# A change to a kernel

A Trainium2 kernel in raw Bass. Each change is traced through the code before it is run; then its result is given, and at the end why.

## The inputs

From the reference program:

~~~python
kernel_name = 'mk_decoder_preln_d1_seqx_r8_4a897d'
~~~

The reference program's inputs, by name, type and shape:

~~~text
x: float32 [32, 64, 512]
ctx_4096: float32 [32, 64, 512]
mask_1x1xSxS2_ff0: float32 [1, 1, 64, 64]
L0_attn_wq: float32 [512, 512]
L0_attn_wk: float32 [512, 128]
L0_attn_wv: float32 [512, 128]
L0_attn_wo: float32 [512, 512]
L0_xattn_Wq: float32 [4096, 512]
L0_xattn_Wk: float32 [1024, 512]
L0_xattn_Wv: float32 [1024, 512]
L0_xattn_Wo: float32 [512, 4096]
L0_xattn_q_norm_w: float32 [128]
L0_xattn_k_norm_w: float32 [128]
L0_ffn_gate_w: float32 [512, 8]
L0_ffn_up_w: float32 [512, 1024]
L0_ffn_down_w: float32 [1024, 512]
L0_ffn_fc1_w: float32 [512, 256]
L0_ffn_fc2_w: float32 [256, 512]
L0_ffn_expert_w: float32 [256, 256]
L0_ffn_ln_gamma: float32 [512]
L0_ffn_ln_beta: float32 [512]
~~~

## The kernel

This version passes the check below. Parts that the changes do not touch are left out, as marked.

~~~python
from contextlib import ExitStack
import numpy as np
import concourse.bass as bass
from concourse import mybir
F32 = mybir.dt.float32
FR = mybir.dt.float32r
BF16 = mybir.dt.bfloat16
ALU = mybir.AluOpType
ACT = mybir.ActivationFunctionType
AX_X = mybir.AxisListType.X
P = 128
D = 512
KC = D // P
SEQ = 64
BATCH = 32
HALVES = 2
HALF = BATCH * SEQ // HALVES
NT = HALF // P
NSEQ = HALF // SEQ
NG = 8
REP = 4
# ... lines 22 to 27 left out
COLS = 512
UNITS1 = NSEQ * 2
# ... lines 30 to 36 stand in the diff
URING = 6
SRING = 3
W_KV, W_Q, W_O, W_OT = 0, 1024, 3072, 5120
W_H = 4096
PIECES = [(W_KV, 512), (W_KV + 512, 512), (W_Q, 1024), (W_Q + 1024, 1024), (W_O, 1024), (W_O + 1024, 1024)]
# ... lines 42 to 52 stand in the diff
           "*ln6 *ln7 *ctx6 *ctx7 " + SELF_END)
LAST = FFN + " latt3 up30 up31 up32 up33"
def numbered(names, first):
    return {name.strip("*"): first + n for n, name in enumerate(names.split())
            if name[0] == "*" or name in SELF_END.split()}
def ffn_numbered(names):
# ... lines 59 to 64 stand in the diff
    def __init__(self, sem, n0, n1, n2, n3, by=1):
        self.sem, self.n0, self.n1, self.n2, self.n3, self.by = sem, n0, n1, n2, n3, by
class Place:
    def __init__(self, stage, half, turn=None):
        self.stage, self.half, self.turn = stage, half, turn
    def at(self, c, k):
        value = c.n0 + k
        if self.stage > 1:
            value += c.n1
        if self.stage > 2:
            value += NG * c.n2
        value = self.half * (c.by * (c.n1 + NG * c.n2 + c.n3)) + c.by * value
        if self.stage == 2 and c.n2:
            value = self.turn * (c.by * c.n2) + value
        return value
    def piece(self, n):
        first = self.half * N_PIECES + (0, 6, 6 + 6 * NG)[self.stage - 1] + n
        return first, (self.turn * 6 + first if self.stage == 2 else first)
    def slot(self, n):
        return self.piece(n)[0] % SRING
    def landed(self, n):
        loads = 16 * (self.piece(n)[0] // SRING + 1)
        return self.turn * (16 * 6 // SRING) + loads if self.stage == 2 else loads
def decoder_block(nc, x_in, ctx_in, mask_in, w_self, w_cross, qn_in, kn_in, w_ffn,
                  f1g_in, expt_in, fc2_in, gamma_in, beta_in, out):
    with ExitStack() as stack:
        def sb(name, shape, dt=F32):
            return stack.enter_context(nc.sbuf_tensor(name, shape, dt))
        def bank(name):
            return stack.enter_context(nc.psum_tensor(name, [P, COLS], F32))
        credited = []
        def count(name, n0, n1, n2, n3, by=1):
            c = Count(stack.enter_context(nc.semaphore(name)), n0, n1, n2, n3, by)
            if n0:
                credited.append(c)
            return c
        x = sb("x", [P, NT, D])
        xn_hi, xn_lo = sb("xn_hi", [P, KC, HALF], FR), sb("xn_lo", [P, KC, HALF], FR)
        cx_hi, cx_lo = sb("cx_hi", [P, KC, HALF], FR), sb("cx_lo", [P, KC, HALF], FR)
        dn_hi = cx_hi[:].rearrange("p k t -> p (k t)")
        dn_lo = cx_lo[:].rearrange("p k t -> p (k t)")
        w_hi, w_lo = sb("w_hi", [P, 6144], FR), sb("w_lo", [P, 6144], FR)
# ... lines 107 to 115 stand in the diff
        w23_hi, w23_lo = sb("w23_hi", [P, 2, D], FR), sb("w23_lo", [P, 2, D], FR)
        f1g_hi, f1g_lo = sb("f1g_hi", [P, KC, LAT + NE], FR), sb("f1g_lo", [P, KC, LAT + NE], FR)
# ... lines 118 to 128 stand in the diff
        gsel = sb("gsel", [P, NG])
        mhalf = sb("mhalf", [P, 16])
        bn = sb("bn", [P, NT, 6])
# ... lines 132 to 137 left out
        q1t = qb[:].rearrange("p (b l r q) -> p b l r q", l=2, r=REP, q=SEQ // 2)
# ... lines 139 to 156 left out
        ht_lo = w_lo[:, W_H:W_H + 2048].rearrange("p (f t) -> p f t", f=INNER // P)
        acc = [bank("acc0"), bank("acc1")]
# ... lines 159 to 167 stand in the diff
        gaps_clear = count("gaps_clear", 0, 1, 0, 0)
        const_ld, const_made, wqk_made, w23_rdy, w23_hi_done, w23_lo_done, f1g_hi_done, f1g_lo_done = (
            count(n, 0, 0, 0, 0) for n in ("const_ld", "const_made", "wqk_made", "w23_rdy", "w23_hi_done",
# ... lines 171 to 177 left out
        w_lo_done = stack.enter_context(nc.semaphore("w_lo_done"))
        zone_clear = count("zone_clear", 0, 0, 0, 0)
        acc_rdy = count("acc_rdy", 1, ACC1, TURN, ACC3)
        acc_free = [count(f"acc_free{i}", 1, ACC1 // 2, TURN // 2, ACC3 // 2) for i in range(2)]
        ctx_hi_done = count("ctx_hi_done", 0, NT, 0, 0)
        ln_bn, ln_aggr, ln_veps, ln_rstd, ln_xn, ln_hi_done = (
            count(n, 0, 2 * NT, 0, NT) for n in ("ln_bn", "ln_aggr", "ln_veps", "ln_rstd", "ln_xn", "ln_hi_done"))
        q_sum = count("q_sum", 2, 0, NT, 0)
        k_sum = count("k_sum", 2, 0, CHUNKS, 0)
# ... lines 187 to 193 stand in the diff
        sc_rdy, s_add, s_max, s_sub, s_exp, s_sum, s_rec, s_nrm, pt_rdy, pt_done = (
            count(n, 1, UNITS1, CHUNKS, 0) for n in ("sc_rdy", "s_add", "s_max", "s_sub", "s_exp", "s_sum",
                                                     "s_rec", "s_nrm", "pt_rdy", "pt_done"))
        ot_hi_done = count("ot_hi_done", 0, NT, CHUNKS, 0)
        ot_lo_done = count("ot_lo_done", 2, NT, CHUNKS, 0)
        ot_hi_half, ot_lo_half = (count(n, 0, 0, 0, CHUNKS - 1) for n in ("ot_hi_half", "ot_lo_half"))
        y_rdy = count("y_rdy", 1, NT, NT, NT)
        y_free = count("y_free", 2, NT, NT, NT)
        hsq_done, ht_hi_done, ht_lo_done = (
            count(n, 0, 0, 0, 4 * CHUNKS) for n in ("hsq_done", "ht_hi_done", "ht_lo_done"))
        latt_hi_done = count("latt_hi_done", 0, 0, 0, CHUNKS)
        top_done, route_done, y_bn, y_aggr, y_ve, y_rs, xb_done, x_out = (
            count(n, 0, 0, 0, NT) for n in ("top_done", "route_done", "y_bn", "y_aggr", "y_ve", "y_rs",
# ... lines 207 to 219 stand in the diff
                return (w_hi, w_lo)[part][:, at:at + width], width
            if n in (3, 4, 5, 7):
# ... lines 222 to 225 left out
        def evacuated(eng, at, n):
            eng.wait_ge(acc_free[n % 2].sem, at(acc_free[n % 2], n // 2 + 1))
        def tile_of(a, i):
            return a[:, :, i * P:(i + 1) * P]
        def carry_wait_dve():
            nc.vector.memset(scrap[:, 0:1], 0.0)
        def blocks(columns):
            return columns[:].rearrange("p (k t) -> p k t", k=4)
        def by_sequence(columns):
            return columns.rearrange("p (b h q) -> p b h q", b=2, h=REP)
        def by_head(columns):
            return columns.rearrange("p (h b q) -> p b h q", b=2, h=REP)
        def spread(small, count_, width):
# ... lines 239 to 246 stand in the diff
        def _(sp):
            def load_constants():
                sp.dma_start(qrow, qn_in.rearrange("d o -> o d").to_broadcast([P, HD2])).then_inc(const_ld.sem, 16)
# ... lines 250 to 258 left out
                sp.dma_start(beta[:], beta_in.to_broadcast([P, D])).then_inc(const_ld.sem, 16)
            def load_piece(place, source, n):
                first, number = place.piece(n)
                if first >= SRING:
                    sp.wait_ge(w_lo_done, number - SRING + 1)
                width = source.shape[-1]
                sp.dma_start(stage[:, place.slot(n), 0:width], source).then_inc(w_ld[place.slot(n)], 16)
# ... lines 266 to 334 left out
        def _(pe):
# ... lines 336 to 342 left out
            def pieces_split(place, last):
                pe.wait_ge(w_hi_done, place.piece(last)[1] + 1)
                pe.wait_ge(w_lo_done, place.piece(last)[1] + 1)
            def transpose_tile(at, n, source):
                to = acc_bank(at, n)
                for k in range(4):
                    ins = nc.tensor.transpose(to[:, k * P:(k + 1) * P], source[:, k * P:(k + 1) * P], ident[:])
                ins.then_inc(acc_rdy.sem, 1)
# ... lines 351 to 353 left out
            def project_kv(at, n, m, a_hi, a_lo):
                to = acc_bank(at, n)
                for t in range(2):
                    i = 2 * m + t
                    for k in range(KC):
                        w = slice(W_KV + k * 256, W_KV + (k + 1) * 256)
                        ins = split_mm(to[:, t * 256:(t + 1) * 256],
                                       a_hi[:, k, i * P:(i + 1) * P], a_lo[:, k, i * P:(i + 1) * P],
# ... lines 362 to 376 stand in the diff
                    pe.wait_ge(ot_hi_done.sem, at(ot_hi_done, made))
                    pe.wait_ge(ot_lo_done.sem, at(ot_lo_done, made))
                    pe.wait_ge(y_free.sem, at(y_free, free))
                hi, lo = (blocks(o[:, i % 2, :]) for o in (ot_hi, ot_lo))
                w = slice(W_O + h * D, W_O + (h + 1) * D)
                ins = split_mm(to[:], hi[:, h], lo[:, h], w_hi[:, w], w_lo[:, w], h == 0, h == REP - 1)
                if h == REP - 1:
                    ins.then_inc(y_rdy.sem, 1)
            def project_out(at, i, made):
                for h in range(REP):
                    project_part(at, i, made, h, y[i % 2], i - 1)
# ... lines 388 to 398 left out
            def project_chunk_q(place, k):
                if k % CHUNKS == 0:
                    pieces_split(place, 6 * (k // CHUNKS) + 3)
                for t in range(2):
                    i = 2 * (k % CHUNKS) + t
                    to = acc_bank(*use(place, k, C_Q + t))
# ... lines 405 to 416 left out
            def self_kv(half, m):
                at = Place(1, half).at
                to = proj_bank(half, f"kv{m}")
# ... lines 420 to 429 left out
                ins.then_inc(proj_rdy.sem, 1)
            def self_query_part(half, n, k):
                at = Place(1, half).at
                s, r = n // REP, n % REP
                if n == 0 and k % 2 == 0:
                    pieces_split(Place(1, half), 2 + k // 2)
                if r == 0 and k == 0:
                    for i in range(4 * s, 4 * s + 4):
                        evacuated(pe, at, A1[half][f"ln{i}"])
# ... lines 439 to 444 stand in the diff
                w = slice(W_Q + k * D + r * P, W_Q + k * D + (r + 1) * P)
                ins = split_mm(to[:], w_hi[:, w], w_lo[:, w],
# ... lines 447 to 453 stand in the diff
            def transpose_ctx(half, i):
# ... lines 455 to 496 left out
            def self_attention(half):
                place = Place(1, half)
                at = place.at
                def transpose_keys(m):
                    pe.wait_ge(proj_out.sem, at(proj_out, PROJ[half][f"kv{2 * m + 1}"] + 1))
                    to = acc_bank(at, A1[half][f"kt{m}"])
                    for k in range(4):
                        ins = nc.tensor.transpose(to[:, k * P:(k + 1) * P], kv[:, 4 * m + k, 0:P], ident[:])
                    ins.then_inc(acc_rdy.sem, 1)
# ... lines 506 to 508 left out
                    pe.wait_ge(w23_lo_done.sem, 2)
# ... lines 510 to 533 stand in the diff
                        to = ot1[32 * k:32 * (k + 1)].rearrange("p (b r l q) -> p b l r q", b=2, r=REP, l=2)
                        ins = nc.tensor.matmul(to[:, b % 2, l], vbd[:, b % 4, k, :],
                                               probt[:, u % 2, k * P:(k + 1) * P], start=True, stop=True)
# ... lines 537 to 540 left out
                self_queries(half, 5)
# ... lines 542 to 590 stand in the diff
                pe.wait_ge(qt_done.sem, at(qt_done, k + 1))
                pe.wait_ge(sib_done.sem, at(sib_done, k + 1))
                pe.wait_ge(s_add.sem, at(s_add, k))
                pe.wait_ge(ot_lo_done.sem, at(ot_lo_done, max(k - 1, 0) if after is None else after))
                for t in range(2):
                    for j in range(4):
                        for i in range(4):
                            rows = slice(32 * i, 32 * (i + 1))
# ... lines 599 to 604 left out
                ins.then_inc(sc_rdy.sem, 1)
            def transpose_probs2(at, k, tile):
                pe.wait_ge(s_nrm.sem, at(s_nrm, k + 1))
                pe.wait_ge(y_free.sem, at(y_free, tile + 1))
                for n in range(4):
                    ins = nc.tensor.transpose(y[0][:, n * P:(n + 1) * P], prob[:, k % PRING, n * P:(n + 1) * P],
                                              ident[:])
                ins.then_inc(pt_rdy.sem, 1)
            def values2(place, k, scored):
# ... lines 614 to 617 left out
                for t in range(2):
                    for b in range(2):
                        rows = slice(b * SEQ, (b + 1) * SEQ)
# ... lines 621 to 640 left out
            def last_turn_and_ffn(half):
# ... lines 642 to 644 left out
                def up(q, m):
# ... lines 646 to 650 left out
                    to = acc_bank(at, A3[half][f"up{q}{m}"])
# ... lines 652 to 657 left out
                def latent(q):
                    for t in range(2):
                        to = acc_bank(at, A3[half][f"lat{q}{t}"])
# ... lines 661 to 666 left out
                def transpose_latent(q):
                    for t in range(2):
                        evacuated(pe, at, A3[half][f"lat{q}{t}"])
                    to = acc_bank(at, A3[half][f"latt{q}"])
# ... lines 671 to 760 left out
        def _(act):
            def split_piece(place, n):
                act.wait_ge(w_ld[place.slot(n)], place.landed(n))
                target, width = piece_target(place.stage, n, 0)
                nc.scalar.copy(target, stage[:, place.slot(n), 0:width]).then_inc(w_hi_done, 1)
            def transposed_hi(at, n, target, done):
                act.wait_ge(acc_rdy.sem, at(acc_rdy, n + 1))
                nc.scalar.copy(target, blocks(acc[n % 2])).then_inc(done.sem, 1)
            def exps(at, u, buffer):
                act.wait_ge(s_sub.sem, at(s_sub, u + 1))
                nc.scalar.activation(prob[:, buffer, :], prob[:, buffer, :], ACT.Exp).then_inc(s_exp.sem, 1)
            def unit_exps(at, u):
                act.wait_ge(s_sub.sem, at(s_sub, u + 1))
                pr = seen(u, u % URING)
# ... lines 775 to 781 stand in the diff
                at, n = use(place, k, C_KV)
                act.wait_ge(acc_rdy.sem, at(acc_rdy, n + 1))
# ... lines 784 to 787 left out
                nc.scalar.activation(ksq[:, k % 2], whole[:, :, 0:P], ACT.Square).then_inc(acc_free[n % 2].sem, 1)
            def queries(place, k, t):
                at, n = use(place, k, C_Q + t)
                act.wait_ge(acc_rdy.sem, at(acc_rdy, n + 1))
# ... lines 792 to 795 left out
                nc.scalar.activation(qsq[:, t], blocks(acc[n % 2]), ACT.Square).then_inc(acc_free[n % 2].sem, 1)
# ... lines 797 to 800 left out
            def self_kv(half, m):
                at, n = Place(1, half).at, PROJ[half][f"kv{m}"]
                act.wait_ge(proj_rdy.sem, at(proj_rdy, n + 1))
                nc.scalar.copy(kv[:, 2 * m:2 * m + 2, :], quad[:, n % 4].rearrange("p (t c) -> p t c", t=2)
                               ).then_inc(proj_out.sem, 1)
            def self_queries(half, q):
                at = Place(1, half).at
                s, r = q // REP, q % REP
                if s == 0:
# ... lines 810 to 815 stand in the diff
                    source, done = acc[n % 2][:], acc_free[n % 2]
                nc.scalar.mul(q1t[:, s * 8:(s + 1) * 8, :, r, :],
                              source.rearrange("p (b l q) -> p b l q", b=8, l=2), HD1 ** -0.5).then_inc(done.sem, 1)
# ... lines 819 to 853 left out
            def second_projections():
# ... lines 855 to 861 left out
                act.wait_ge(x_out.sem, Place(3, 0).at(x_out, NT))
# ... lines 863 to 875 left out
                self_kv(1, 3)
# ... lines 877 to 887 stand in the diff
                        act.wait_ge(proj_out.sem, at(proj_out, PROJ[half]["kv3"] + 1))
                    if b >= 4:
                        act.wait_ge(pv_done.sem, at(pv_done, 2 * b - 6))
                    rows = slice((b % 2) * SEQ, (b % 2 + 1) * SEQ)
                    values = kv[rows, b // 2, P:2 * P].rearrange("p (i g d) -> p g i d", i=4, g=2)
                    for g2 in range(2):
                        ins = nc.scalar.copy(own_block(b % 4, g2), values[:, g2])
# ... lines 895 to 947 stand in the diff
                sibling_keys(first.at, 0)
                queries(first, 1, 1)
# ... lines 950 to 963 left out
            def evacuate_probs2(at, k):
                act.wait_ge(pt_rdy.sem, at(pt_rdy, k + 1))
                nc.scalar.copy(probt[:, k % 2, :], y[0][:]).then_inc(pt_done.sem, 1)
# ... lines 967 to 1094 left out
        def _(dve):
            def rest(target, whole, high):
                return nc.vector.tensor_tensor(target, whole, high.bitcast(F32), ALU.subtract)
# ... lines 1098 to 1141 left out
            def row_max(at, u, buffer):
                dve.wait_ge(s_add.sem, at(s_add, u + 1))
                nc.vector.tensor_reduce(pmax[:, buffer, :], prob[:, buffer, :].rearrange("p (g k) -> p g k", g=8),
                                        AX_X, ALU.max).then_inc(s_max.sem, 1)
            def sums(at, u, buffer):
                dve.wait_ge(s_exp.sem, at(s_exp, u + 1))
                nc.vector.tensor_reduce(psum_[:, buffer, :], prob[:, buffer, :].rearrange("p (g k) -> p g k", g=8),
                                        AX_X, ALU.add).then_inc(s_sum.sem, 1)
                dve.wait_ge(s_sum.sem, at(s_sum, u + 1))
                nc.vector.reciprocal(prec[:, buffer, :], psum_[:, buffer, :]).then_inc(s_rec.sem, 1)
            def output_lo(at, i):
                dve.wait_ge(ot_hi_done.sem, at(ot_hi_done, i + 1))
                rest(by_head(ot_lo[:, i % 2, :]), by_sequence(ot1), by_head(ot_hi[:, i % 2, :])
                     ).then_inc(ot_lo_done.sem, 1)
            def update_x(at, i):
                dve.wait_ge(y_rdy.sem, at(y_rdy, i + 1))
                nc.vector.tensor_tensor(x[:, i % NT, :], y[i % 2][:], x[:, i % NT, :], ALU.add).then_inc(y_free.sem, 1)
            def constants():
                dve.wait_ge(const_ld.sem, 16 * N_CONST)
# ... lines 1161 to 1168 stand in the diff
                    dve.wait_ge(w23_hi_done.sem, l + 1)
                    rest(w23_lo[:, l, :], y[l][:], w23_hi[:, l, :]).then_inc(w23_lo_done.sem, 1)
# ... lines 1171 to 1226 left out
            def key_squares(place, k):
                before, n = use(place, k, C_KV)
                evacuated(dve, before, n)
                nc.vector.tensor_reduce(qkss[:, k % 2, 2 * REP:], ksq[:, k % 2], AX_X, ALU.add).then_inc(k_sum.sem, 1)
            def query_squares(place, k, t):
                before, n = use(place, k, C_Q + t)
# ... lines 1233 to 1240 left out
            def scale_chunk(at, k):
                dve.wait_ge(qk_rs.sem, at(qk_rs, k + 1))
                c = k % CHUNKS
                for t in range(2):
                    keys = kv[:, 2 * c + t, 0:P]
# ... lines 1246 to 1248 left out
                q = qraw[:, t:t + 2].rearrange("p t h d -> p (t h) d")
                nc.vector.tensor_tensor(q, q, spread(qkrs[:, k % 2, 0:2 * REP], 2 * REP, HD2), ALU.mult
# ... lines 1251 to 1265 stand in the diff
                                            ).then_inc(s_max.sem, 1)
                def unit_sums(u):
                    dve.wait_ge(s_exp.sem, at(s_exp, u + 1))
                    nc.vector.tensor_reduce(psum_[:, u % URING, :], seen(u, u % URING), AX_X, ALU.add
                                            ).then_inc(s_sum.sem, 1)
                    dve.wait_ge(s_sum.sem, at(s_sum, u + 1))
# ... lines 1272 to 1324 stand in the diff
                key_squares(first, 1)
                query_squares(first, 1, 0)
# ... lines 1327 to 1344 left out
            def weights_lo(place, n):
                dve.wait_ge(w_lo_done, place.piece(n)[1])
                dve.wait_ge(w_hi_done, place.piece(n)[1] + 1)
                high, width = piece_target(place.stage, n, 0)
                low, _ = piece_target(place.stage, n, 1)
                rest(low, stage[:, place.slot(n), 0:width], high).then_inc(w_lo_done, 1)
# ... lines 1351 to 1555 left out
        def _(pool):
            def split_piece(place, n):
                pool.wait_ge(w_hi_done, place.piece(n)[1] + 1)
                high, width = piece_target(place.stage, n, 0)
                low, _ = piece_target(place.stage, n, 1)
                nc.gpsimd.tensor_tensor(low, stage[:, place.slot(n), 0:width], high.bitcast(F32), ALU.subtract
# ... lines 1562 to 1567 stand in the diff
                c = slice(strip * 256, (strip + 1) * 256)
                ins = nc.gpsimd.tensor_tensor(low[:, c], stage[:, place.slot(n), c], high[:, c].bitcast(F32),
                                              ALU.subtract)
                if (strip + 1) * 256 == width:
                    ins.then_inc(w_lo_done, 1)
            def rsqrt(target, source, width):
                return nc.gpsimd.tensor_tensor(target, source, mhalf[:, 0:width], ALU.pow)
            def layernorm_rstd(at, first, i):
                pool.wait_ge(ln_veps.sem, at(ln_veps, first + i + 1))
                rsqrt(rstd[:, i:i + 1], veps[:, i:i + 1], 1).then_inc(ln_rstd.sem, 1)
# ... lines 1578 to 1582 left out
            def normalise_probs(at, u, buffer):
                pool.wait_ge(s_rec.sem, at(s_rec, u + 1))
                pr = prob[:, buffer, :].rearrange("p (g k) -> p g k", g=8)
                nc.gpsimd.tensor_tensor(pr, pr, spread(prec[:, buffer, :], 8, SEQ), ALU.mult).then_inc(s_nrm.sem, 1)
            def unit_subtract_max(at, u):
                pool.wait_ge(s_max.sem, at(s_max, u + 1))
                pr = seen(u, u % URING)
                nc.gpsimd.tensor_tensor(pr, pr, spread(pmax[:, u % URING, :], 8, pr.shape[-1]), ALU.subtract
                                        ).then_inc(s_sub.sem, 1)
            def unit_normalise(at, u):
                pool.wait_ge(s_rec.sem, at(s_rec, u + 1))
                pr = seen(u, u % URING)
                nc.gpsimd.tensor_tensor(pr, pr, spread(prec[:, u % URING, :], 8, pr.shape[-1]), ALU.mult
                                        ).then_inc(s_nrm.sem, 1)
# ... lines 1597 to 1634 left out
            def norm_rsqrt(at, k):
                pool.wait_ge(qk_ve.sem, at(qk_ve, k + 1))
                rsqrt(qkrs[:, k % 2, :], qkve[:, k % 2, :], 2 * REP + 2).then_inc(qk_rs.sem, 1)
            def self_attention(half):
# ... lines 1639 to 1649 left out
                pool.wait_ge(acc_rdy.sem, at(acc_rdy, A1[half]["ctx7"] + 1))
                nc.gpsimd.memset(prob[:, 0:URING, :].rearrange("p (r two) (g k) -> p two r g k", two=2, g=8)[:, 0, :, :, 32:],
                                 0.0).then_inc(gaps_clear.sem, 1)
                for p in range(-AHEAD, NSEQ):
# ... lines 1654 to 1673 stand in the diff
                norm_rsqrt(first.at, 1)
                layernorm_rstd(at, NT, 7)
# ... lines 1676 to 1678 left out
            def slot(place, k, next_group=True):
                at = place.at
                if k == 0:
                    pool.wait_ge(w_lo_done, place.piece(4)[1])
# ... lines 1683 to 1808 left out
~~~

## The check

Each version is built for the chip and then run in the instruction-level simulator with its race detector on. The run must end, and the outputs must be finite and agree with the reference within bounds. A version can fail by a data race, a semaphore race, a deadlock, NaN or inf, wrong values, a read of memory that it has not written, or a refusal by the build. The simulator fills memory that was never written with NaN and refuses most reads of bytes that still belong to an earlier tile.

## Change 1, to the kernel above

~~~diff
--- before.py
+++ after.py
@@ -30,7 +30,7 @@
 CHUNKS = NT // 2
 USES = 3
 TURN = USES * CHUNKS
-ACC1 = 3 * NT + 6
+ACC1 = 2 * NT + 4
 ACC3 = NT + 7 * CHUNKS
 AHEAD = 2
 PRING = 4
@@ -42,11 +42,9 @@
 N_PIECES = 6 + 6 * NG + 8
 N_CONST = 14
 C_KV, C_Q = 0, 1
-EARLY = {name: n for n, name in enumerate(
-    ["lx5", "lx6", (1, C_KV), (1, C_Q), (1, C_Q + 1), (2, C_KV), (2, C_Q), (2, C_Q + 1), "lx7"])}
 FFN = ("ln0 ln1 lat00 lat01 up00 ln2 ln3 up01 latt0 ln4 up02 ln5 up03 lat10 lat11 ln6 ln7 latt1 "
        "up10 up11 up12 up13 lat20 lat21 latt2 up20 up21 up22 up23 lat30 lat31")
-SELF_END = "kt0 q4 kt1 q5 q6 q7 lx0 lx1 lx2 lx3 lx4 ckv cq0 cq1"
+SELF_END = "kt0 q4 kt1 q5"
 FIRST = ("*ln0 *ln1 *ln2 *ln3 *ln4 *ln5 *ctx0 *ctx1 *ln6 *ln7 "
          "*ctx2 *ctx3 *ctx4 *ctx5 *ctx6 *ctx7 " + SELF_END)
 BETWEEN = (FFN + " *ln0 *ln1 latt3 up30 up31 up32 up33 *ln2 *ln3 *ln4 *ln5 *ctx0 *ctx1 *ctx2 *ctx3 *ctx4 *ctx5 "
@@ -59,6 +57,7 @@
     return {name: n for n, name in enumerate(names.split()) if name[0] != "*" and name not in SELF_END.split()}
 PROJ = [{name: n for n, name in enumerate(names.split())}
         for names in ("kv0 kv1 q0 q1 kv2 q2 kv3 q3", "kv0 kv1 q0 kv2 q1 q2 q3 kv3")]
+SOLO = {name: n for n, name in enumerate("q6 q7 lx0 lx1 lx2 lx3 lx4 lx5 lx6 lx7".split())}
 A1 = [numbered(FIRST, 0), numbered(BETWEEN, -ACC3)]
 A3 = [ffn_numbered(BETWEEN), ffn_numbered(LAST)]
 class Count:
@@ -107,9 +106,9 @@
         stage = sb("stage", [P, SRING, 1024])
         qb = sb("qb", [P, 4096])
         kv = sb("kv", [P, NT, 2 * P])
-        kt = sb("kt", [P, HALF])
+        kk = sb("kk", [P, 2, HALF])
+        kt, kspace = kk[:, 0], kk[:, 1]
         vbd = sb("vbd", [P, 4, 4, 32])
-        kspace = sb("kspace", [P, 1024])
         prob = sb("prob", [P, URING, COLS])
         probt = sb("probt", [P, 2, COLS])
         xn = sb("xn", [P, 2, D])
@@ -118,11 +117,11 @@
         beta = sb("beta", [P, D])
         latt_hi, latt_lo = sb("latt_hi", [P, 2, 2 * P], FR), sb("latt_lo", [P, 2, 2 * P], FR)
         scrap = sb("scrap", [P, 2])
-        kbd = kspace[:].rearrange("p (r g k) -> p r g k", r=2, g=NG)
-        qsq = kspace[:].rearrange("p (t h d) -> p t h d", t=2, h=REP)
+        qsq = kspace.rearrange("p (t h d) -> p t h d", t=2, h=REP)
         ksq = sb("ksq", [P, 2, 2, P])
         ident = sb("ident", [P, P])
-        ident_b, causal_b = sb("ident_b", [P, P], BF16), sb("causal_b", [P, NG, SEQ // 2], BF16)
+        query_b, causal_b = sb("query_b", [P, REP, SEQ // 2], BF16), sb("causal_b", [P, 2, SEQ // 2], BF16)
+        query_f, parity = sb("query_f", [P, SEQ // 2]), sb("parity", [P, 2])
         causal = sb("causal", [P, SEQ // 2])
         mask = sb("mask", [P, 2, SEQ])
         wrow = sb("wrow", [P, HD2])
@@ -159,9 +158,9 @@
         quad = stack.enter_context(nc.psum_tensor("quad", [P, 4, COLS], F32))
         ot = quad[:, 2:4]
         y = [bank("y0"), bank("y1")]
-        sc = [quad[:, 0, 0:256].rearrange("p (g k) -> p g k", g=NG), quad[:, 1].rearrange("p (g k) -> p g k", g=NG)]
-        pt = [quad[:, 3], y[1]]
-        ot1 = quad[:, 2]
+        near = quad[:, :, 0:SEQ].rearrange("p i (g k) -> p i g k", g=2)
+        far = quad[:, :, SEQ:3 * SEQ].rearrange("p i (g k) -> p i g k", g=2)
+        pt1, ot1, solo = acc[0][:], acc[1][:], y[1][:]
         both_ot = ot.rearrange("p b (n q) -> p b n q", q=SEQ)
         const_step = count("const_step", 0, 0, 0, 0)
         causal_made = count("causal_made", 0, 0, 0, 0)
@@ -187,7 +186,8 @@
         qk_ve, qk_rs, qk_nrm = (count(n, 0, 0, CHUNKS, 0) for n in ("qk_ve", "qk_rs", "qk_nrm"))
         proj_rdy, proj_out = (count(n, 0, 8, 0, 0) for n in ("proj_rdy", "proj_out"))
         kt_done, sib_done, qt_done = (count(n, 0, 0, CHUNKS, 0) for n in ("kt_done", "sib_done", "qt_done"))
-        kbd_done = count("kbd_done", 0, NSEQ, 0, 0)
+        solo_rdy, solo_free = (count(n, 0, len(SOLO), 0, 0) for n in ("solo_rdy", "solo_free"))
+        parity_made = count("parity_made", 0, 0, 0, 0)
         vbd_done = count("vbd_done", 0, NSEQ, 0, 0)
         pv_done = count("pv_done", 0, UNITS1, 0, 0)
         ot_rdy = count("ot_rdy", 0, 0, CHUNKS, 0)
@@ -207,13 +207,7 @@
                                             "xb_done", "x_out"))
         block = stack.enter_context(nc.Block())
         def use(place, k, j):
-            if k == 0 and j < 3:
-                return Place(1, place.half).at, A1[place.half][("ckv", "cq0", "cq1")[j]]
-            return place.at, EARLY.get((k, j), USES * k + j)
-        def lx(half, i):
-            if i < NT - 3:
-                return Place(1, half).at, A1[half][f"lx{i}"]
-            return Place(2, half, 0).at, EARLY[f"lx{i}"]
+            return place.at, USES * k + j
         def piece_target(stage_no, n, part):
             if stage_no < 3:
                 at, width = PIECES[n % 6]
@@ -239,8 +233,6 @@
             return small.unsqueeze(2).to_broadcast([P, count_, width])
         def seen(u, buffer):
             return prob[:, buffer, :].rearrange("p (g k) -> p g k", g=8)[:, :, 0:32 if u % 2 == 0 else SEQ]
-        def self_y(i):
-            return y[1 if i == NT - 1 else 0]
         def own_block(r, g2):
             return vbd[g2 * SEQ:(g2 + 1) * SEQ, r, :, g2 * HD1:(g2 + 1) * HD1]
         @block.sync
@@ -362,15 +354,10 @@
                                        w_hi[:, w], w_lo[:, w], k == 0, k == KC - 1)
                 ins.then_inc(acc_rdy.sem, 1)
             def transpose_probs(at, u, buffer):
-                if u == 0:
-                    pe.wait_ge(y_free.sem, at(y_free, 0))
-                    pe.wait_ge(ot_lo_done.sem, at(ot_lo_done, 0))
-                    pe.wait_ge(gaps_clear.sem, at(gaps_clear, 1))
                 pe.wait_ge(s_nrm.sem, at(s_nrm, u + 1))
-                pe.wait_ge(pt_done.sem, at(pt_done, max(u - 1, 0)))
-                to = pt[u % 2]
+                pe.wait_ge(pt_done.sem, at(pt_done, u))
                 for k in range(4):
-                    ins = nc.tensor.transpose(to[:, k * P:(k + 1) * P], prob[:, buffer, k * P:(k + 1) * P], ident[:])
+                    ins = nc.tensor.transpose(pt1[:, k * P:(k + 1) * P], prob[:, buffer, k * P:(k + 1) * P], ident[:])
                 ins.then_inc(pt_rdy.sem, 1)
             def project_part(at, i, made, h, to, free):
                 if h == 0:
@@ -439,6 +426,10 @@
                 if s == 0:
                     number = PROJ[half][f"q{n}"]
                     to = proj_bank(half, f"q{n}") if k == 0 else quad[:, number % 4]
+                elif n >= 6:
+                    to = solo
+                    if k == 0:
+                        pe.wait_ge(solo_free.sem, at(solo_free, SOLO[f"q{n}"]))
                 else:
                     number = A1[half][f"q{n}"]
                     to = acc_bank(at, number) if k == 0 else acc[number % 2]
@@ -447,7 +438,7 @@
                                xn_hi[:, k, s * COLS:(s + 1) * COLS], xn_lo[:, k, s * COLS:(s + 1) * COLS],
                                k == 0, k == KC - 1)
                 if k == KC - 1:
-                    ins.then_inc((acc_rdy if s else proj_rdy).sem, 1)
+                    ins.then_inc((proj_rdy if s == 0 else acc_rdy if n < 6 else solo_rdy).sem, 1)
             def self_queries(half, n):
                 for k in range(KC):
                     self_query_part(half, n, k)
@@ -510,24 +501,32 @@
                 def scores1(b):
                     if b == 0:
                         pe.wait_ge(proj_out.sem, at(proj_out, 8))
+                        evacuated(pe, at, A1[half]["kt0"])
                     if b == NSEQ // 2:
-                        for n in range(REP, 2 * REP):
+                        evacuated(pe, at, A1[half]["kt1"])
+                        for n in (4, 5):
                             evacuated(pe, at, A1[half][f"q{n}"])
-                    pe.wait_ge(kbd_done.sem, at(kbd_done, b + 1))
-                    near, far = (slice(l * SEQ // 2, (l + 1) * SEQ // 2) for l in range(2))
-                    queries = [q1t[:, b, l].rearrange("p r q -> p (r q)") for l in range(2)]
-                    pe.wait_ge(s_add.sem, at(s_add, max(2 * b - 1, 0)))
-                    nc.tensor.matmul(sc[0], queries[0], kbd[:, b % 2, :, near], start=True, stop=False)
-                    nc.tensor.matmul(sc[0], ident_b[:], causal_b[:], start=False, stop=True).then_inc(sc_rdy.sem, 1)
+                        pe.wait_ge(solo_free.sem, at(solo_free, 2))
                     pe.wait_ge(s_add.sem, at(s_add, 2 * b))
-                    nc.tensor.matmul(sc[1], queries[1], kbd[:, b % 2], start=True, stop=False)
-                    nc.tensor.matmul(sc[1][:, :, far], ident_b[:], causal_b[:], start=False, stop=True
-                                     ).then_inc(sc_rdy.sem, 1)
+                    for l, scores in enumerate((near, far)):
+                        keys = slice(b * SEQ, b * SEQ + (l + 1) * SEQ // 2)
+                        for i in range(4):
+                            rows = slice(32 * i, 32 * (i + 1))
+                            nc.tensor.matmul(scores[:, i], q1t[rows, b, l].rearrange("p r q -> p (r q)"),
+                                             kk[rows, :, keys], start=True, stop=False)
+                        for i in range(4):
+                            rows = slice(32 * i, 32 * (i + 1))
+                            ins = nc.tensor.matmul(scores[:, i, :, l * SEQ // 2:],
+                                                   query_b[rows].rearrange("p r q -> p (r q)"), causal_b[rows],
+                                                   start=False, stop=True)
+                        ins.then_inc(sc_rdy.sem, 1)
                 def values1(u):
                     b, l = u // 2, u % 2
                     i = b // 2
                     pe.wait_ge(pt_done.sem, at(pt_done, u + 1))
                     pe.wait_ge(vbd_done.sem, at(vbd_done, b + 1))
+                    if u == 0:
+                        evacuated(pe, at, A1[half]["q5"])
                     if u % 4 == 0:
                         pe.wait_ge(ot_lo_done.sem, at(ot_lo_done, i))
                     for k in range(4):
@@ -542,49 +541,74 @@
                 scores1(1)
                 def second_norm(i):
                     pe.wait_ge(ln_xn.sem, at(ln_xn, NT + i + 1))
-                    transpose_tile(*lx(half, i), xn[:, i % 2, :])
-                def query_parts(p):
-                    for k in (2 * p, 2 * p + 1):
-                        self_query_part(half, 6 + k // 4, k % 4)
+                    pe.wait_ge(solo_free.sem, at(solo_free, SOLO[f"lx{i}"]))
+                    for k in range(4):
+                        ins = nc.tensor.transpose(solo[:, k * P:(k + 1) * P], xn[:, i % 2, k * P:(k + 1) * P], ident[:])
+                    ins.then_inc(solo_rdy.sem, 1)
+                def normed(i):
+                    pe.wait_ge(solo_free.sem, at(solo_free, SOLO[f"lx{i}"] + 1))
+                def behind(p, second):
+                    if p == 0:
+                        for k in ((2,) if second else (0, 1)):
+                            self_query_part(half, 6, k)
+                    elif p == 1:
+                        if not second:
+                            self_query_part(half, 6, 3)
+                    elif p < 4:
+                        self_query_part(half, 7, 2 * (p - 2) + second)
+                    else:
+                        if p == 4 and not second:
+                            pieces_split(place, 5)
+                        i = (p - 4) // 2
+                        project_part(at, i, i + 1, 2 * (p % 2) + second, y[0], i)
+                pe.wait_ge(y_free.sem, at(y_free, 0))
+                pe.wait_ge(gaps_clear.sem, at(gaps_clear, 1))
                 for p in range(NSEQ + 1):
                     if p + AHEAD < NSEQ:
                         scores1(p + AHEAD)
-                    if p == 0:
-                        query_parts(0)
                     if p >= 1:
                         values1(2 * p - 2)
                         values1(2 * p - 1)
+                    if p == 0:
+                        behind(0, 0)
+                        evacuated(pe, at, A1[half]["kt1"])
                     if p < NSEQ:
                         transpose_probs(at, 2 * p, (2 * p) % URING)
+                    if p > 0:
+                        behind(p, 0)
+                    else:
+                        behind(0, 1)
+                    if p < NSEQ:
                         transpose_probs(at, 2 * p + 1, (2 * p + 1) % URING)
-                    if 0 < p < 4:
-                        query_parts(p)
-                    if p == 4:
-                        pieces_split(place, 5)
-                    if p >= 4:
-                        i = (p - 4) // 2
-                        for h in (2 * (p % 2), 2 * (p % 2) + 1):
-                            project_part(at, i, i + 1, h, self_y(i), i)
-                    if p >= 8 and p % 2 == 0:
-                        second_norm((p - 8) // 2)
+                    if p > 0:
+                        behind(p, 1)
+                    if p >= 9 and p % 2 == 1:
+                        second_norm((p - 9) // 2)
                 for h in (2, 3):
-                    project_part(at, 6, 7, h, self_y(6), 6)
+                    project_part(at, 6, 7, h, y[0], 6)
+                second_norm(4)
                 first = Place(2, half, 0)
                 project_chunk_kv(first, 0)
+                second_norm(5)
+                pe.wait_ge(ot_lo_done.sem, at(ot_lo_done, NT))
+                normed(1)
                 project_chunk_q(first, 0)
-                second_norm(5)
                 second_norm(6)
                 project_chunk_kv(first, 1)
+                normed(3)
                 project_chunk_q(first, 1)
-                project_out(at, NT - 1, NT)
+                for h in range(REP):
+                    project_part(at, 7, NT, h, y[0], 7)
                 scores2(first, 0)
                 project_chunk_kv(first, 2)
+                normed(5)
                 project_chunk_q(first, 2)
                 second_norm(7)
                 scores2(first, 1)
-                transpose_probs2(first.at, 0, -2)
+                transpose_probs2(first.at, 0, -1)
                 project_chunk_kv(first, 3)
                 values2(first, 0, 2)
+                normed(7)
                 project_chunk_q(first, 3)
             def scores2(place, k, after=None):
                 at = place.at
@@ -775,7 +799,7 @@
                 nc.scalar.activation(pr, pr, ACT.Exp).then_inc(s_exp.sem, 1)
             def evacuate_probs(at, u, buffer):
                 act.wait_ge(pt_rdy.sem, at(pt_rdy, u + 1))
-                nc.scalar.copy(probt[:, buffer, :], pt[buffer][:]).then_inc(pt_done.sem, 1)
+                nc.scalar.copy(probt[:, buffer, :], pt1).then_inc(pt_done.sem, 1)
             def output_hi(i):
                 nc.scalar.copy(by_head(ot_hi[:, i % 2, :]), by_sequence(ot1)).then_inc(ot_hi_done.sem, 1)
             def keys_and_values(place, k):
@@ -810,6 +834,9 @@
                     n = PROJ[half][f"q{q}"]
                     act.wait_ge(proj_rdy.sem, at(proj_rdy, n + 1))
                     source, done = quad[:, n % 4], proj_out
+                elif q >= 6:
+                    act.wait_ge(solo_rdy.sem, at(solo_rdy, SOLO[f"q{q}"] + 1))
+                    source, done = solo, solo_free
                 else:
                     n = A1[half][f"q{q}"]
                     act.wait_ge(acc_rdy.sem, at(acc_rdy, n + 1))
@@ -877,11 +904,6 @@
             def self_attention(half):
                 place = Place(1, half)
                 at = place.at
-                def keys_out(m):
-                    n = A1[half][f"kt{m}"]
-                    act.wait_ge(acc_rdy.sem, at(acc_rdy, n + 1))
-                    nc.scalar.copy(kt[:, m * COLS:(m + 1) * COLS], acc[n % 2][:]).then_inc(acc_free[n % 2].sem, 1)
-                keys_out(0)
                 def spread_values(b):
                     if b == 0:
                         act.wait_ge(zone_clear.sem, 1)
@@ -895,53 +917,55 @@
                     ins.then_inc(vbd_done.sem, 1)
                 def copy_scores(u):
                     act.wait_ge(sc_rdy.sem, at(sc_rdy, u + 1))
-                    nc.scalar.copy(seen(u, u % URING), sc[u % 2]).then_inc(s_add.sem, 1)
+                    target = seen(u, u % URING).rearrange("p (i g) k -> p i g k", i=4)
+                    nc.scalar.copy(target, far if u % 2 else near).then_inc(s_add.sem, 1)
                 spread_values(0)
                 spread_values(1)
                 if half == 0:
                     act.wait_ge(wqk_made.sem, 1)
                     act.wait_ge(f1g_lo_done.sem, 1)
                 self_queries(half, 4)
-                keys_out(1)
                 def second_norm_hi(i):
-                    n_at, n = lx(half, i)
-                    transposed_hi(n_at, n, tile_of(xn_hi, i), ln_hi_done)
+                    act.wait_ge(solo_rdy.sem, at(solo_rdy, SOLO[f"lx{i}"] + 1))
+                    nc.scalar.copy(tile_of(xn_hi, i), blocks(solo)).then_inc(ln_hi_done.sem, 1)
                 for p in range(-AHEAD, NSEQ + 1):
                     scored = p + AHEAD < NSEQ
                     if p == -1:
                         self_queries(half, 5)
                     if scored:
                         copy_scores(2 * (p + AHEAD))
-                    if 0 <= p + 1 < NSEQ:
-                        unit_exps(at, 2 * (p + 1) + 1)
+                        copy_scores(2 * (p + AHEAD) + 1)
+                    if 0 <= p < NSEQ:
+                        evacuate_probs(at, 2 * p, 0)
                     if scored:
-                        copy_scores(2 * (p + AHEAD) + 1)
                         unit_exps(at, 2 * (p + AHEAD))
                     if p >= 2 and p % 2 == 0:
                         i = (p - 2) // 2
                         act.wait_ge(pv_done.sem, at(pv_done, 4 * i + 4))
                         output_hi(i)
                     if 0 <= p < NSEQ:
-                        evacuate_probs(at, 2 * p, 0)
                         evacuate_probs(at, 2 * p + 1, 1)
+                    if scored:
+                        unit_exps(at, 2 * (p + AHEAD) + 1)
                     if p in (1, 3):
                         self_queries(half, 6 + p // 2)
-                    if p >= 8 and p % 2 == 0:
-                        second_norm_hi((p - 8) // 2)
+                    if p >= 9 and p % 2 == 1:
+                        second_norm_hi((p - 9) // 2)
                     if 0 <= p < NSEQ - 2:
                         spread_values(p + 2)
-                    if p in (1, 3, 5, 9):
-                        n = (1, 3, 5, 9).index(p)
+                    if p in (0, 2, 4, 7):
+                        n = (0, 2, 4, 7).index(p)
                         if n > 1:
-                            act.wait_ge(acc_rdy.sem, at(acc_rdy, A1[half]["q7"] + 1))
+                            act.wait_ge(solo_rdy.sem, at(solo_rdy, 2))
                         else:
                             act.wait_ge(proj_rdy.sem, at(proj_rdy, 8))
                         split_piece(Place(2, half, 0), n)
                 first = Place(2, half, 0)
+                second_norm_hi(4)
                 keys_and_values(first, 0)
+                second_norm_hi(5)
                 queries(first, 0, 0)
                 queries(first, 0, 1)
-                second_norm_hi(5)
                 second_norm_hi(6)
                 keys_and_values(first, 1)
                 queries(first, 1, 0)
@@ -1161,8 +1185,13 @@
                 dve.wait_ge(const_made.sem, 2)
                 nc.vector.scalar_tensor_tensor(wrow[:], wrow[:], HD2 ** -0.5, qrow, ALU.mult, ALU.mult
                                                ).then_inc(wqk_made.sem, 1)
-                nc.vector.tensor_copy(ident_b[:], ident[:])
-                nc.vector.tensor_copy(causal_b[:], causal[:].unsqueeze(1).to_broadcast([P, NG, SEQ // 2])
+                nc.vector.tensor_reduce(query_f[:], ident[:].rearrange("p (r q) -> p q r", r=REP), AX_X, ALU.add
+                                        ).then_inc(parity_made.sem, 1)
+                nc.vector.tensor_reduce(parity[:], gsel[:].rearrange("p (i g) -> p g i", g=2), AX_X, ALU.add
+                                        ).then_inc(parity_made.sem, 1)
+                dve.wait_ge(parity_made.sem, 2)
+                nc.vector.tensor_copy(query_b[:], query_f[:].unsqueeze(1).to_broadcast([P, REP, SEQ // 2]))
+                nc.vector.tensor_copy(causal_b[:], causal[:].unsqueeze(1).to_broadcast([P, 2, SEQ // 2])
                                       ).then_inc(causal_made.sem, 1)
             def experts_lo():
                 for l in range(2):
@@ -1251,15 +1280,15 @@
                                         ).then_inc(qk_nrm.sem, 1)
             def self_attention(half):
                 at = Place(1, half).at
-                def spread_keys(b):
-                    if b % (NSEQ // 2) == 0:
-                        evacuated(dve, at, A1[half][f"kt{2 * b // NSEQ}"])
-                    if b >= 2:
-                        dve.wait_ge(sc_rdy.sem, at(sc_rdy, 2 * b - 2))
-                    nc.vector.tensor_tensor(kbd[:, b % 2], kt[:, b * SEQ:(b + 1) * SEQ].unsqueeze(1).to_broadcast(
-                        [P, NG, SEQ]), spread(gsel[:], NG, SEQ), ALU.mult).then_inc(kbd_done.sem, 1)
-                spread_keys(0)
-                spread_keys(1)
+                def keys_out(m):
+                    n = A1[half][f"kt{m}"]
+                    dve.wait_ge(acc_rdy.sem, at(acc_rdy, n + 1))
+                    for g in range(2):
+                        ins = nc.vector.tensor_scalar(kk[:, g, m * COLS:(m + 1) * COLS], acc[n % 2][:],
+                                                      parity[:, g:g + 1], None, ALU.mult)
+                    ins.then_inc(acc_free[n % 2].sem, 1)
+                keys_out(0)
+                keys_out(1)
                 def unit_max(u):
                     dve.wait_ge(s_add.sem, at(s_add, u + 1))
                     nc.vector.tensor_reduce(pmax[:, u % URING, :], seen(u, u % URING), AX_X, ALU.max
@@ -1272,53 +1301,53 @@
                     nc.vector.reciprocal(prec[:, u % URING, :], psum_[:, u % URING, :]).then_inc(s_rec.sem, 1)
                 def updated(i):
                     dve.wait_ge(y_rdy.sem, at(y_rdy, i + 1))
-                    nc.vector.tensor_tensor(x[:, i, :], self_y(i)[:], x[:, i, :], ALU.add).then_inc(y_free.sem, 1)
+                    nc.vector.tensor_tensor(x[:, i, :], y[0][:], x[:, i, :], ALU.add).then_inc(y_free.sem, 1)
                 def second_statistics(i):
                     dve.wait_ge(y_free.sem, at(y_free, i + 1))
                     statistics(at, NT, i)
                 def second_norm(i):
                     dve.wait_ge(ln_rstd.sem, at(ln_rstd, NT + i + 1))
                     if i >= 2:
-                        before, n = lx(half, i - 2)
-                        dve.wait_ge(acc_rdy.sem, before(acc_rdy, n + 1))
+                        dve.wait_ge(solo_rdy.sem, at(solo_rdy, SOLO[f"lx{i - 2}"] + 1))
                     nc.vector.tensor_scalar(xn[:, i % 2, :], x[:, i, :], mv[:, i, 0:1], rstd[:, i:i + 1],
                                             ALU.subtract, ALU.mult).then_inc(ln_xn.sem, 1)
                 def second_norm_lo(i):
-                    before, n = lx(half, i)
                     dve.wait_ge(ln_hi_done.sem, at(ln_hi_done, NT + i + 1))
-                    rest(tile_of(xn_lo, i), blocks(acc[n % 2]), tile_of(xn_hi, i)).then_inc(acc_free[n % 2].sem, 1)
+                    rest(tile_of(xn_lo, i), blocks(solo), tile_of(xn_hi, i)).then_inc(solo_free.sem, 1)
+                first = Place(2, half, 0)
                 for p in range(-AHEAD, NSEQ + 1):
                     scored = p + AHEAD < NSEQ
-                    if 2 <= p + 3 < NSEQ:
-                        spread_keys(p + 3)
+                    if scored:
+                        unit_max(2 * (p + AHEAD))
+                        unit_max(2 * (p + AHEAD) + 1)
                     if p >= 6 and p % 2 == 0:
                         updated((p - 6) // 2)
-                    if p >= 9 and p % 2 == 1:
-                        second_norm_lo((p - 9) // 2)
+                    if p >= 11 and p % 2 == 1:
+                        second_norm_lo((p - 11) // 2)
                     if scored:
-                        unit_max(2 * (p + AHEAD))
-                    if 0 <= p + 1 < NSEQ:
-                        unit_sums(2 * (p + 1) + 1)
-                    if scored:
-                        unit_max(2 * (p + AHEAD) + 1)
                         unit_sums(2 * (p + AHEAD))
                     if p >= 2 and p % 2 == 0:
                         output_lo(at, (p - 2) // 2)
-                    if p >= 6 and p % 2 == 0:
-                        second_statistics((p - 6) // 2)
+                    if scored:
+                        unit_sums(2 * (p + AHEAD) + 1)
                     if p >= 7 and p % 2 == 1:
-                        second_norm((p - 7) // 2)
-                first = Place(2, half, 0)
+                        second_statistics((p - 7) // 2)
+                    if p >= 8 and p % 2 == 0:
+                        second_norm((p - 8) // 2)
+                    if p in (1, 3):
+                        weights_lo(first, p // 2)
+                second_norm_lo(3)
+                second_statistics(5)
                 second_norm_lo(4)
                 second_norm(5)
                 updated(6)
                 second_statistics(6)
                 key_squares(first, 0)
+                second_norm_lo(5)
                 second_norm(6)
                 query_squares(first, 0, 0)
                 query_squares(first, 0, 1)
                 variance(first.at, 0)
-                second_norm_lo(5)
                 second_norm_lo(6)
                 scale_chunk(first.at, 0)
                 transposed(first, 0)
@@ -1562,6 +1591,7 @@
                                         ).then_inc(w_lo_done, 1)
             def split_strip(place, n, strip):
                 if strip == 0:
+                    pool.wait_ge(w_lo_done, place.piece(n)[1])
                     pool.wait_ge(w_hi_done, place.piece(n)[1] + 1)
                 high, width = piece_target(place.stage, n, 0)
                 low, _ = piece_target(place.stage, n, 1)
@@ -1654,20 +1684,15 @@
                     scored = p + AHEAD < NSEQ
                     if scored:
                         unit_subtract_max(at, 2 * (p + AHEAD))
-                    if p >= 7 and p % 2 == 1:
-                        layernorm_rstd(at, NT, (p - 7) // 2)
-                    if 0 <= p + 1 < NSEQ:
-                        unit_normalise(at, 2 * (p + 1) + 1)
+                        unit_subtract_max(at, 2 * (p + AHEAD) + 1)
+                    if p >= 8 and p % 2 == 0:
+                        layernorm_rstd(at, NT, (p - 8) // 2)
                     if scored:
-                        unit_subtract_max(at, 2 * (p + AHEAD) + 1)
                         unit_normalise(at, 2 * (p + AHEAD))
-                    if 2 <= p < 14:
-                        strip = p - 2
-                        if strip < 4:
-                            split_strip(Place(2, half, 0), strip // 2, strip % 2)
-                        else:
-                            split_strip(Place(2, half, 0), 1 + strip // 4, strip % 4)
-                for i in (5, 6):
+                        unit_normalise(at, 2 * (p + AHEAD) + 1)
+                    if 5 <= p < 13:
+                        split_strip(Place(2, half, 0), 2 + (p - 5) // 4, (p - 5) % 4)
+                for i in (4, 5, 6):
                     layernorm_rstd(at, NT, i)
                 first = Place(2, half, 0)
                 norm_rsqrt(first.at, 0)
~~~

### Trace

1. Hunks in order.
- `ACC1` goes from 30 to 20 (NT = 1024/128 = 8, CHUNKS = 4, NSEQ = 16).
- `EARLY` is removed; `SELF_END` becomes `kt0 q4 kt1 q5`; `SOLO` numbers ten uses.
- `kt` and `kspace` become the halves of `kk`; `kbd` goes; `query_b`, `query_f`, `parity` are new; `causal_b` shrinks.
- PSUM: `near`, `far` span four `quad` banks; `pt1` = `acc[0]`, `ot1` = `acc[1]`, `solo` = `y[1]`.
- Semaphores `solo_rdy`, `solo_free`, `parity_made` replace `kbd_done`.
- `use` loses its special cases; `lx` and `self_y` go.
- PE: `transpose_probs` writes `pt1`; q6, q7 go to `solo`; `scores1` uses four row tiles; loop and tail reordered.
- ACT: `keys_out` removed, copies from `near`/`far`, loop reordered.
- DVE: new constants, `keys_out`, reordered loop, `weights_lo` at p = 1, 3.
- POOL: `split_strip` gains a `w_lo_done` wait; strips move.

2. Acc counts. FIRST holds 16 starred names plus 4, which is 20 = `ACC1`. kt0 = 16 and kt1 = 18 use `acc[0]`; q4 = 17 and q5 = 19 use `acc[1]`. Stage 2 turn 0 number n has value 20 + n, in PE order kv0, q0, kv1, and so on. The numbering is contiguous.

3. Score banks. Row tile i writes `near[:, i]` (columns 0..63) and `far[:, i]` (64..191) of bank i only. The Trainium skill, page "PSUM — Partial Sum Buffer", says different row tiles may not write one bank together; each has its own. Does far's `start=True` spoil near? It clears bits, not data, and near's mask matmul is issued earlier; that page says matmuls complete in program order. Against ACT, `s_add >= 1 + 2b` means copies 0..2b−1 are finished before `scores1(b)`.

4. Within one b, does ACT read a bank while PE still writes it? `ins.then_inc(sc_rdy.sem, 1)` stands inside `for l, scores in enumerate((near, far))`, with no wait between l = 0 and l = 1. For b = 0: after the l = 0 mask matmul `sc_rdy` becomes 2. ACT `copy_scores(0)` waits `at(sc_rdy, 1)` = 2 and reads `near`, columns 0..63 of banks 0 to 3, all 128 partitions. PE meanwhile runs the eight l = 1 matmuls into columns 64..191 of the same four banks, all partitions. ACT's read is ordered after l = 0 only; PE's l = 1 writes wait on nothing from ACT until `s_add` at b = 1. In the passing code `sc[0]` was bank 0 and `sc[1]` bank 1, so these two never met. The same PSUM page states that a TensorE write and a ScalarE read of one bank and quadrant collide even at disjoint columns, and that guards go by bank. This pair is unordered on every b from 0 to 15: a PSUM bank conflict.

5. New matmul operands. `q1t[rows, b, l]` gives 32 × 128 and `kk[rows, :, keys]` gives 32 × 2 × 32 or 64; both start at partition 32i, output 64 or 128 columns. The mask pair is bf16 with bf16, output `scores[:, i, :, 32:]` of shape 2 × 32 for far. Starts 0/32/64/96 are legal tile positions. `keys_out` has one PSUM tensor input and an SBUF pointer scalar on DVE, which is allowed. No refusal follows from these lines.

6. Constants. `query_f` and `parity` are written with `parity_made` increments, and `wait_ge(parity_made, 2)` precedes the copy into `query_b`. `causal_made` rides the later copy; PE's wait on it is in lines left out. The writers of `ident` and `gsel` are left out too.

7. `kk` writes. `keys_out(0)` fills columns 0..511 of both halves, covered by `evacuated(kt0)` at b = 0; `keys_out(1)` fills 512..1023, covered at b = 8 (keys start at 512). Two reads of `acc[n % 2]`, with the increment on the second, on DVE's in-order queue. `kspace` aliases `qsq`: ACT's `queries(first, 0, 0)` waits `acc_rdy` from cq matmuls issued after `scores1(15)`, so the key reads are done.

8. `pt1` in `acc[0]`. The first transpose follows `evacuated(kt1)`. `pt_done >= 1 + u` holds transpose u behind evacuation u−1; u = 31 needs 32. Stage 2's kv0 into `acc[0]` comes after `values1(31)`, which waited `pt_done` at 32 evacuations. Closed by that wait.

9. `ot1` in `acc[1]`. `values1(0)` waits `evacuated(q5)`. Tile i waits `ot_lo_done >= 2 + i`, that is `output_lo(i−1)`. ACT's `output_hi` and DVE's `output_lo` are chained by `ot_hi_done`. Number 1 of stage 2 (cq0) writes `acc[1]` after `wait_ge(ot_lo_done, at(.., NT))` = 10, all eight tiles. Safe.

10. `solo`. `solo_free` has no credit: q6 needs 0, q7 needs 1, lx0 needs 2, lx7 needs 9. For q6 in half 0, `y[1]` was read by `experts_lo`; `pe.wait_ge(w23_lo_done.sem, 2)` stands before. The `y_free` wait now sits before the loop and covers half 1. `normed(1)`, `(3)`, `(5)`, `(7)` need 4, 6, 8, 10, and increments are serial, so both tiles of each chunk have `xn_lo`.

11. Cycles. PE `second_norm(i)` at p = 9 + 2i needs DVE `second_norm(i)` at p = 8 + 2i and `second_norm_lo(i−1)` at p = 9 + 2i. For i = 1: DVE at p = 11 first runs `unit_max(26)`, `(27)`, which need `scores1(13)`, issued at the start of PE p = 11, before `second_norm(1)`; ACT's copies precede only work already fed. `scores1(8)` at p = 6 needs `solo_free` 2, given at ACT p = 3 after PE's q7 parts at p = 2, 3. ACT p = 3 evacuates u = 7 first, transposed before `behind(3, 1)`. Tail: DVE `second_norm_lo(3)`, statistics 5, `second_norm_lo(4)`; PE `second_norm(4)` needs lo(3) and `ln_xn` from DVE p = 16, with POOL `rstd(4)` after its loop. No cycle appears.

12. Weights. `w_lo_done`: pieces 0, 1 of stage 2 by DVE at p = 1, 3 (waits 6, 7), pieces 2, 3 by POOL strips from p = 5 and 9 with waits 8 and 9. Each increment is gated on the previous value, so they stay serial. ACT splits at p = 0, 2, 4, 7; pieces 2, 3 overwrite W_Q after `solo_rdy` 2, the last q7 matmul. Ordered.

13. Space. `kk` equals `kt` plus `kspace`; the new small tensors replace larger `ident_b` and `causal_b`. No growth.

14. Weighing. Steps 5 to 13 close on printed waits or on left-out lines. Step 4 does not close: ACT's read of `near` and PE's writes of `far` share banks 0 to 3 with no semaphore between them, first at b = 0 of half 0. The forecast is a data race reported as a PSUM bank conflict; a pass would need the checker to compare bytes only.

Verdict before the run: it fails with a data race (chance of passing: 12 in 100).

### Result

The version failed with a data race.

~~~text
PsumBankConflict: PSUM bank conflict (core 0): Activation READ(quad) and the earlier PE WRITE(quad) both use PSUM bank 2, partitions 0-31, and nothing orders them: the earlier instruction is PE instruction #245 and engine Activation is only synchronized with PE instructions through #240.
Prior Instruction I-669 :  PE Matmult out=[dt.float32@quad_set+96:[[2048, 128], [64, 2], [1, 32]]] in=[dt.bfloat16@causal_b_set:[[64, 32], [1, 64]], dt.bfloat16@query_b_set:[[128, 32], [1, 128]]] start_tensor_calc=False stop_tensor_calc=True tile_size=(32, 128) tile_position=(0, 0) 
Current Instruction I-7372 : ACT TensorCopy wait:S[sc_rdy]>=2 out=[dt.float32@prob_set:[[3072, 128], [64, 8], [1, 32]]] in=[dt.float32@quad_set:[[2048, 128], [512, 4], [1, 64]]]  update:S[s_add]++1
~~~

## Trying a fix

Step 4 found it. The wait `S[sc_rdy]>=2` is `copy_scores(0)`, ordered through PE #240, near's last mask matmul; #245 is far's first, at `quad_set+96`. A repair must hold every near copy behind its block's far matmuls; the wait in `copy_scores` does that once.

~~~diff
--- before.py
+++ after.py
@@ -917,5 +917,5 @@
                     ins.then_inc(vbd_done.sem, 1)
                 def copy_scores(u):
-                    act.wait_ge(sc_rdy.sem, at(sc_rdy, u + 1))
+                    act.wait_ge(sc_rdy.sem, at(sc_rdy, u - u % 2 + 2))
                     target = seen(u, u % URING).rearrange("p (i g) k -> p i g k", i=4)
                     nc.scalar.copy(target, far if u % 2 else near).then_inc(s_add.sem, 1)
~~~

Both copies of block b now wait for `sc_rdy` at 2b + 2, so far's writes precede them; `scores1(b + 1)` already waits for `s_add` at 2b + 2. No increment changes, and PE has no wait between the near and far matmuls, so no cycle arises. The remaining risk is a second fault hidden behind this first-block stop, in the reordered loops, bank reuse or left-out stage 2 lines. The printed waits appear to close those places, which favours a pass. Chance of passing: 80 in 100.

The patched version passed the check.

The pass confirms that the wait in `copy_scores` cures the race; the patched version was not run on a chip. It gives up the overlap of the near copy with the same block's far matmuls and keeps the four-bank layout. The text before the patch says a repair "must hold every near copy behind its block's far matmuls". That is one way: PE could also wait for the near copy before the far matmuls, or the two could use separate banks.

## Why change 1 failed

The deciding rule comes from the Trainium skill, page "PSUM — Partial Sum Buffer": two engines that access one bank and quadrant at the same time collide, even at disjoint columns. Before the change, `sc[0]` and `sc[1]` lay in separate banks, so the `u + 1` wait sufficed.

A chip would be harmed too wherever the copy overlaps the far matmuls in time: by that page, overlapping accesses raise `PSUM_COLLISION` and the reader mostly gets wrong data (not run).

The trace in hindsight. Step 4 decided it. One detail is false: "bank i" (step 3), "banks 0 to 3" (steps 4 and 14) and "`sc[0]` was bank 0 and `sc[1]` bank 1" (step 4) are indices into `quad`, not PSUM bank numbers; the message puts `quad[:, 0]` in PSUM bank 2. The result settles step 14's doubt: for two different engines in PSUM the checker compares bank and quadrant, not bytes. Step 6 rested on left-out lines, as it says itself. The trace named no second fault, and the patched version passes with the lines of steps 5 to 13 untouched.

To carry over. When a change moves two PSUM results into different columns of one bank and quadrant, check that each read by another engine is ordered against every matmul into that bank and quadrant: either the read waits for the matmul, or the matmul waits for the read.
